# A change to a kernel

A Trainium2 kernel in raw Bass. Each change is traced through the code before it is run; then its result is given, and at the end why.

## The inputs

From the reference program:

~~~python
kernel_name = 'mk_perceiver_d1_seqx_r4_ab7ae9'
~~~

The reference program's inputs, by name, type and shape:

~~~text
x: float32 [1, 128, 256]
ctx_1024: float32 [1, 12544, 256]
L0_xattn_W: float32 [256, 256]
L0_xattn_b: float32 [256]
L0_attn_proj_w: float32 [256, 768]
L0_attn_proj_b: float32 [768]
L0_attn_filter_time: float32 [2, 1, 512, 256]
L0_ffn_norm_g: float32 [256]
L0_ffn_norm_b: float32 [256]
L0_ffn_slot_g: float32 [256]
L0_ffn_slot_b: float32 [256]
L0_ffn_scale: float32 [1]
L0_ffn_slot_embeds: float32 [16, 64, 256]
L0_ffn_Wg: float32 [16, 256, 512]
L0_ffn_bg: float32 [16, 512]
L0_ffn_Wu: float32 [16, 256, 512]
L0_ffn_bu: float32 [16, 512]
L0_ffn_Wd: float32 [16, 512, 256]
L0_ffn_bd: float32 [16, 256]
~~~

## The kernel

This version passes the check below. Parts that the changes do not touch are left out, as marked.

~~~python
import concourse.bass as bass
from concourse import mybir
from contextlib import ExitStack
def perceiver_kernel(nc, x, ctx_in, xattn_W, proj_w, proj_b, filter_time, norm_g, norm_b,
                     scale, slot_embeds, Wg, Wu, Wd, biases, columns, tables, out):
    fp32 = mybir.dt.float32
    fp32r = mybir.dt.float32r
    ALU = mybir.AluOpType
    ACT = mybir.ActivationFunctionType
    AX = mybir.AxisListType
    P = 128
    D = x.shape[2]
    DK = D // P
    KEYS = ctx_in.shape[1]
    TILES = KEYS // P
    GT = 4
    GROUPS = -(-TILES // GT)
    LAST = GROUPS - 1
    LAST_T = TILES - LAST * GT
    RING = 4
    LOOPS = (GROUPS - 5) // RING
    FIRST = 3
    ORDER = filter_time.shape[0]
    E, SL = slot_embeds.shape[0], slot_embeds.shape[1]
    F = Wg.shape[2]
    FC = F // P
    PAIRS = E * SL // P
    SLOTS = E * SL
    WSLOTS = 5
    EARLY = 2
    BSLOTS = 3
# ... lines 32 to 35 left out
    def tiles_of(g):
        return LAST_T if g == LAST else GT
    st = ExitStack()
    with st:
# ... lines 40 to 43 left out
        bank = [st.enter_context(nc.psum_tensor(f"bank{i}", [P, 512], fp32)) for i in range(8)]
        tab = sb("tab", [P, 5, P])
        ident, dft_c, dft_s, inv_c, inv_s = (tab[:, i, :] for i in range(5))
        x_sb = sb("x_sb", [P, D])
        x1 = sb("x1", [P, D])
        x2 = sb("x2", [P, D])
        xh = sb("xh", [P, D])
        xhT = sb("xhT", [P, DK, P])
        xn = sb("xn", [P, D])
        xnT = sb("xnT", [P, DK, P])
# ... lines 54 to 56 left out
        neg_half = sb("neg_half", [P, PAIRS])
        zero = sb("zero", [P, 1])
        col = sb("col", [P, 5, DK])
# ... lines 60 to 62 left out
        pb = sb("pb", [P, 3 * D])
        filt = sb("filt", [P, ORDER, D])
        spec = sb("spec", [P, ORDER, 3, D])
# ... lines 66 to 70 left out
        alpha = sb("alpha", [P, RING])
        s0 = sb("s0", [P, 1])
        lsum = sb("lsum", [P, 1])
        linv = sb("linv", [P, 1])
        O = sb("O", [P, D])
# ... lines 76 to 78 left out
        se_stat = sb("se_stat", [P, PAIRS, 6])
        se_mv = sb("se_mv", [P, PAIRS, 2])
        se_rstd = sb("se_rstd", [P, PAIRS])
        early_gu = sb("early_gu", [P, 2, 2 * EARLY, DK, F])
        early_d = sb("early_d", [P, 2 * EARLY, FC, D])
        bias = sb("bias", [P, BSLOTS, 2 * F + D])
        att = ExitStack()
        prob = sb("prob", [P, 2, GT * P], fp32, att)
        pT_hi = sb("pT_hi", [P, 2, GT * P], fp32r, att)
        pT_lo = sb("pT_lo", [P, 2, GT * P], fp32r, att)
        q_hi = sb("q_hi", [P, DK, P], fp32r, att)
        q_lo = sb("q_lo", [P, DK, P], fp32r, att)
        raw = sb("raw", [P, RING, GT, D], fp32, att)
        c_hi = sb("c_hi", [P, RING, GT, D], fp32r, att)
        c_lo = sb("c_lo", [P, RING, GT, D], fp32r, att)
        cT_hi = sb("cT_hi", [P, 2, DK, GT * P], fp32r, att)
        cT_lo = sb("cT_lo", [P, 2, DK, GT * P], fp32r, att)
# ... lines 96 to 102 left out
        late_gu = [sb(f"late_gu{i}", [P, 2, 2, DK, F], fp32, ffn) for i in range(EARLY, WSLOTS)]
        late_d = [sb(f"late_d{i}", [P, 2, FC, D], fp32, ffn) for i in range(EARLY, WSLOTS)]
        dT = sb("dT", [P, PAIRS, P], fp32, ffn)
# ... lines 106 to 108 left out
        cmax = sb("cmax", [P, PAIRS], fp32, ffn)
        csum = sb("csum", [P, PAIRS], fp32, ffn)
        cinv = sb("cinv", [P, PAIRS], fp32, ffn)
        rmax = sb("rmax", [P, 1], fp32, ffn)
        rs = sb("rs", [P, 4], fp32, ffn)
        conv = ExitStack()
        p_sb = sb("p_sb", [P, 3 * D], fp32, conv)
# ... lines 116 to 130 left out
        ld_wgu = [sem(f"ld_wgu{i}") for i in range(WSLOTS)]
        ld_wd = [sem(f"ld_wd{i}") for i in range(WSLOTS)]
        ld_bias = [sem(f"ld_bias{i}") for i in range(BSLOTS)]
# ... lines 134 to 144 left out
        spec_ps, spec_rdy = sem("spec_ps"), sem("spec_rdy")
        cT_ps, cThi_rdy, cTlo_rdy = sem("cT_ps"), sem("cThi_rdy"), sem("cTlo_rdy")
# ... lines 147 to 149 left out
        pT_ps, pThi_rdy, pTlo_rdy = sem("pT_ps"), sem("pThi_rdy"), sem("pTlo_rdy")
        chi_rdy, chi2_rdy, clo_rdy = sem("chi_rdy"), sem("chi2_rdy"), sem("clo_rdy")
        pv_ps, O_upd, l_upd = sem("pv_ps"), sem("O_upd"), sem("l_upd")
        proj_ps, v_rdy, freq_ps = sem("proj_ps"), sem("v_rdy"), sem("freq_ps")
        prod_rdy, conv_ps = sem("prod_rdy"), sem("conv_ps")
        x2_rdy, z_rdy, zT_ps, xn_rdy, xnT_rdy = (sem("x2_rdy"), sem("z_rdy"), sem("zT_ps"),
                                                 sem("xn_rdy"), sem("xnT_rdy"))
# ... lines 157 to 160 left out
        rmax_rdy, cexp_rdy = sem("rmax_rdy"), sem("cexp_rdy")
# ... lines 162 to 165 left out
        down_ps, eout_rdy, mix_ps, res_rdy = sem("down_ps"), sem("eout_rdy"), sem("mix_ps"), sem("res_rdy")
# ... lines 167 to 174 left out
        def load_bias(eng, p):
            s = p % BSLOTS
            for a in range(2):
                eng.dma_start(bias[a * SL:(a + 1) * SL, s, :],
                              biases[2 * p + a:2 * p + a + 1, :].broadcast_to([SL, 2 * F + D])
                              ).then_inc(ld_bias[s], 16)
# ... lines 181 to 188 left out
        def load_hidden(eng, p):
            for i, w in enumerate((Wg, Wu)):
                eng.dma_start(w_gu(p % WSLOTS, i, 0, 2).rearrange("p e k f -> p (e k) f"),
                              w[2 * p:2 * p + 2, :, :].rearrange("e (k p) f -> p (e k) f", p=P)
                              ).then_inc(ld_wgu[p % WSLOTS], 16)
        def load_down(eng, p):
            eng.dma_start(w_d(p % WSLOTS, 0, 2).rearrange("p e c o -> p (e c) o"),
                          Wd[2 * p:2 * p + 2, :, :].rearrange("e (c p) o -> p (e c) o", p=P)
                          ).then_inc(ld_wd[p % WSLOTS], 16)
        def transpose_xh(pe, n):
            pe.wait_ge(xh_rdy, n + 1)
            for k in range(DK):
                last = nc.tensor.transpose(bank[1][:, k * P:(k + 1) * P], xh[:, k * P:(k + 1) * P], ident)
# ... lines 202 to 204 left out
        def _(sp):
            sp.dma_start(x_sb[:, :], x[0, :, :]).then_inc(ld_x, 16)
            sp.dma_start(W_sb[:, :, :], xattn_W.rearrange("(k p) d -> p k d", p=P)).then_inc(ld_W, 16)
            def load_rows(g):
                sp.dma_start(raw[:, g % RING, 0:tiles_of(g), :], ctx_v[:, g * GT:g * GT + tiles_of(g), :]
# ... lines 210 to 212 left out
            sp.dma_start(filt[:, :, :], filter_time[:, 0, 0:P, :].rearrange("o t d -> t o d")
                         ).then_inc(ld_filt, 16)
            sp.dma_start(tab[:, 1:5, :], tables[:, 1:5, :]).then_inc(ld_tab, 16)
            load_rows(2)
            sp.dma_start(se, slot_embeds.rearrange("(j a) s d -> (a s) j d", a=2)).then_inc(ld_se, 16)
            load_rows(3)
            with sp.Fori(0, FEED) as n:
                for u in range(RING):
                    sp.wait_ge(score_ps, n * RING + (u + 1))
                    sp.wait_ge(clo_rdy, n * RING + (u + 1))
                    sp.dma_start(raw[:, u, :, :], ctx_v[:, bass.ds(n * (RING * GT) + (RING + u) * GT, GT), :]
                                 ).then_inc(ld_raw[u], 16)
                    if u < 2:
                        sp.dma_start(early_gu[:, u, bass.ds(n, 1), :, :].rearrange("p e k f -> p (e k) f"),
                                     (Wg, Wu)[u][bass.ds(n, 1), :, :].rearrange("e (k p) f -> p (e k) f", p=P)
                                     ).then_inc(ld_early, 16)
                    elif u == 2:
                        sp.dma_start(early_d[:, bass.ds(n, 1), :, :].rearrange("p e c o -> p (e c) o"),
                                     Wd[bass.ds(n, 1), :, :].rearrange("e (c p) o -> p (e c) o", p=P)
                                     ).then_inc(ld_early, 16)
            for g in range(RING * (FEED + 1), GROUPS):
                sp.wait_ge(score_ps, g - RING + 1)
                sp.wait_ge(clo_rdy, g - RING + 1)
                load_rows(g)
                if g == RING * (FEED + 1):
                    sp.dma_start(pw[:, :, :], proj_w.rearrange("(k p) e -> p k e", p=P)).then_inc(ld_pw, 16)
                    sp.dma_start(pb[:, :], proj_b.rearrange("(a n) -> a n", a=1).broadcast_to([P, 3 * D])
                                 ).then_inc(ld_pw, 16)
                if g == RING * (FEED + 1) + 1:
                    for i, v in enumerate((norm_g, norm_b)):
                        sp.dma_start(g_row[:, i, :], v.rearrange("(a n) -> a n", a=1).broadcast_to([P, D])
                                     ).then_inc(ld_row, 16)
            for p in range(BSLOTS):
                load_bias(sp, p)
            sp.wait_ge(pv_ps, GROUPS)
# ... lines 248 to 263 stand in the diff
        LT_BANK = (6, 7, 0)
# ... lines 265 to 278 stand in the diff
            for d in range(DK):
                for e in range(DK):
                    last = nc.tensor.transpose(bank[(0, 6)[d]][:, e * P:(e + 1) * P],
                                               W_sb[:, e, d * P:(d + 1) * P], ident)
                last.then_inc(WT_ps, 1)
            transpose_xh(pe, 0)
            def spectrum(o):
                pe.wait_ge(ld_filt, 16)
                pe.wait_ge(ld_tab, 16)
                nc.tensor.matmul(bank[4 + o][:, 0:D], dft_s, filt[:, o, :], start=True, stop=True)
                nc.tensor.matmul(bank[4 + o][:, D:2 * D], dft_c, filt[:, o, :], start=True, stop=True
                                 ).then_inc(spec_ps, 1)
# ... lines 291 to 297 left out
            def transpose_ctx(loop, g, slot):
                pe.wait_ge(ld_raw[slot], raw_count(loop, g))
                for h in range(DK):
                    if loop is not None or g >= 1:
                        pe.wait_ge(cTlo_rdy, twice(loop, 2 * (g - 1) + h + 1))
                    for t in range(tiles_of(g) if loop is None else GT):
                        last = nc.tensor.transpose(bank[h][:, t * P:(t + 1) * P],
                                                   raw[:, slot, t, h * P:(h + 1) * P], ident)
                    last.then_inc(cT_ps, 1)
            def scores(loop, g, n):
# ... lines 308 to 311 left out
                    pe.wait_ge(prob_rdy, times(loop, g - 1))
                r = g % 2
                for h in range(DK):
                    nc.tensor.matmul(bank[2 + r][:, 0:n], q_hi[:, h, :], cT_hi[:, r, h, 0:n],
                                     start=(h == 0), stop=False)
                    nc.tensor.matmul(bank[2 + r][:, 0:n], q_hi[:, h, :], cT_lo[:, r, h, 0:n],
                                     start=False, stop=False)
                    last = nc.tensor.matmul(bank[2 + r][:, 0:n], q_lo[:, h, :], cT_hi[:, r, h, 0:n],
                                            start=False, stop=(h == DK - 1))
                last.then_inc(score_ps, 1)
            def transpose_prob(loop, g, nt):
# ... lines 323 to 330 stand in the diff
                last.then_inc(pT_ps, 1)
            def weigh(loop, g, slot, nt):
                pe.wait_ge(pTlo_rdy, times(loop, g + 1))
                pe.wait_ge(clo_rdy, times(loop, g + 1))
                if loop is not None or g >= 2:
                    pe.wait_ge(O_upd, times(loop, g - 1))
                r = g % 2
                for t in range(nt):
                    ph, pl = pT_hi[:, r, t * P:(t + 1) * P], pT_lo[:, r, t * P:(t + 1) * P]
                    nc.tensor.matmul(bank[6 + r][:, 0:D], ph, c_hi[:, slot, t, :],
                                     start=(t == 0), stop=False)
# ... lines 342 to 345 left out
                last.then_inc(pv_ps, 1)
            def step(loop, i):
                if i + 1 < GROUPS:
                    transpose_ctx(loop, i + 1, (i + 1) % RING)
                if i < GROUPS:
                    scores(loop, i, GT * P if loop is not None else tiles_of(i) * P)
                if 1 <= i <= GROUPS:
                    transpose_prob(loop, i - 1, GT if loop is not None else tiles_of(i - 1))
                if i >= 2:
                    weigh(loop, i - 2, (i - 2) % RING, GT if loop is not None else tiles_of(i - 2))
            transpose_ctx(None, 0, 0)
            pe.wait_ge(exT_rdy, DK)
            for d in range(DK):
                for e in range(DK):
                    nc.tensor.matmul(bank[3][:, d * P:(d + 1) * P], W_sb[:, e, d * P:(d + 1) * P],
                                     exT[:, e, :], start=(e == 0), stop=(e == DK - 1))
            for e in range(DK):
                last = nc.tensor.matmul(bank[3][:, 2 * P:2 * P + 1], exT[:, e, :], col[:, 0, e:e + 1],
                                        start=(e == 0), stop=(e == DK - 1))
# ... lines 365 to 379 stand in the diff
            pe.wait_ge(ld_pw, 32)
            def project(lo, hi, b):
                for k in range(DK):
                    last = nc.tensor.matmul(bank[b][:, 0:hi - lo], xhT[:, k, :], pw[:, k, lo:hi],
                                            start=(k == 0), stop=(k == DK - 1))
                last.then_inc(proj_ps, 1)
            def transpose_slots(n):
                k, half = n // 2, n % 2
                pe.wait_ge(se_rdy, half + 1)
                if n == 3:
                    pe.wait_ge(seT_rdy, 1)
                for j in range(4):
                    last = nc.tensor.transpose(bank[SE_BANK[n]][:, j * P:(j + 1) * P],
# ... lines 393 to 406 stand in the diff
                for half, inv in ((0, inv_s), (1, inv_c)):
                    pe.wait_ge(prod_rdy, 2 * o + half + 1)
                    for part in range(2):
                        last = nc.tensor.matmul(bank[5][:, 0:D], inv, prod[:, half, part * D:(part + 1) * D],
                                                start=(half == 0 and part == 0),
                                                stop=(half == 1 and part == 1))
                last.then_inc(conv_ps, 1)
                transpose_slots((0, 3)[o])
# ... lines 415 to 421 stand in the diff
            pe.wait_ge(seT_rdy, 4)
            def logits(n):
                lo, hi = PIECES[n]
                for k in range(DK):
                    last = nc.tensor.matmul(bank[3 + n][:, 0:(hi - lo) * P], xnT[:, k, :],
                                            seT[:, k, lo * P:hi * P], start=(k == 0), stop=(k == DK - 1))
                last.then_inc(L_ps, 1)
            def transpose_logits(n):
                lo, hi = PIECES[n]
                pe.wait_ge(L_rdy, n + 1)
                for c in range(lo, hi):
                    last = nc.tensor.transpose(bank[LT_BANK[n]][:, (c - lo) * P:(c - lo + 1) * P],
                                               comb[:, c * P:(c + 1) * P], ident)
                last.then_inc(LT_ps, 1)
            def transpose_dispatch(n):
                lo, hi = PIECES[n]
                pe.wait_ge(dT_rdy, n + 1)
                for c in range(lo, hi):
                    last = nc.tensor.transpose(bank[DISP_BANK[n]][:, (c - lo) * P:(c - lo + 1) * P],
                                               dT[:, c, :], ident)
# ... lines 442 to 450 left out
            def combine_transpose(half):
                pe.wait_ge(cexp_rdy, half + 1)
                if half == 1:
                    pe.wait_ge(combT_rdy, 1)
                for j in range(4):
                    c = 4 * half + j
                    last = nc.tensor.transpose(bank[5][:, j * P:(j + 1) * P], comb[:, c * P:(c + 1) * P], ident)
                last.then_inc(combT_ps, 1)
            logits(0)
            keep_busy(2)
# ... lines 461 to 467 left out
            def hidden_of(p, which, b, done):
                s = p % WSLOTS
# ... lines 470 to 479 left out
            def down_of(p):
                s = p % WSLOTS
# ... lines 482 to 484 left out
                if p >= 1:
                    pe.wait_ge(eout_rdy, p)
# ... lines 487 to 492 left out
            def hidden_transpose(p):
# ... lines 494 to 496 left out
                for c in range(FC):
                    last = nc.tensor.transpose(bank[3][:, c * P:(c + 1) * P], hid[:, c * P:(c + 1) * P], ident)
                last.then_inc(hidT_ps, 1)
            def mix_of(p):
                pe.wait_ge(eout_rdy, p + 1)
                if p == 0:
                    pe.wait_ge(combT_rdy, 2)
                last = nc.tensor.matmul(bank[1][:, 0:D], combT[:, p, :], eout[:, :],
                                        start=(p == 0), stop=(p == PAIRS - 1))
                last.then_inc(mix_ps, 1)
            for p in range(PAIRS + 1):
                if p < PAIRS:
# ... lines 509 to 513 left out
                if p <= 1:
                    transpose_dispatch(p + 1)
                if p == 2:
                    pe.wait_ge(slots_rdy, 5)
                    combine_transpose(0)
                if p >= 1:
                    hidden_transpose(p - 1)
                if p < PAIRS:
                    if p >= 2:
                        pe.wait_ge(up_rdy, p - 1)
                    hidden_of(p, 1, UP_BANK[p % 2], up_ps)
                if p <= 1:
# ... lines 526 to 534 stand in the diff
        def _(act):
            act.dma_start(ident, tables[:, 0, :]).then_inc(ld_ident, 16)
            act.dma_start(col[:, :, :], columns).then_inc(ld_col, 16)
            act.dma_start(scale_b[:, :], scale.rearrange("(a n) -> a n", a=1).broadcast_to([P, 1])
                          ).then_inc(ld_scale, 16)
            act.wait_ge(WT_ps, 1)
            nc.scalar.activation(WT[:, 0, :], bank[0][:, 0:D], ACT.Copy).then_inc(WT_rdy, 1)
            act.wait_ge(ld_col, 16)
# ... lines 543 to 550 stand in the diff
            def spectrum(o):
                act.wait_ge(spec_ps, o + 1)
                nc.scalar.activation(spec[:, o, 0:2, :].rearrange("p a d -> p (a d)"), bank[4 + o][:, :], ACT.Copy
# ... lines 554 to 561 stand in the diff
                    nc.scalar.activation(cT_hi[:, g % 2, h, 0:n], bank[h][:, 0:n], ACT.Copy
                                         ).then_inc(cThi_rdy, 1)
            def rows_hi(loop, g, slot, nt):
                act.wait_ge(ld_raw[slot], raw_count(loop, g))
                if loop is not None or g >= RING:
                    act.wait_ge(pv_ps, times(loop, g - RING + 1))
                nc.scalar.activation(c_hi[:, slot, nt // 2:nt, :], raw[:, slot, nt // 2:nt, :], ACT.Copy
                                     ).then_inc(chi2_rdy, 1)
            def prob_hi(loop, g, n):
                act.wait_ge(pT_ps, times(loop, g + 1))
                if g >= 2:
                    act.wait_ge(pv_ps, times(loop, g - 1))
                nc.scalar.activation(pT_hi[:, g % 2, 0:n], bank[4 + g % 2][:, 0:n], ACT.Copy
                                     ).then_inc(pThi_rdy, 1)
            def exps(loop, g, n):
# ... lines 577 to 579 left out
                nc.scalar.activation(prob[:, g % 2, 0:n], bank[2 + g % 2][:, 0:n], ACT.Exp,
                                     bias=ebias[:, g % RING:g % RING + 1],
                                     accum_out=rsum[:, g % RING:g % RING + 1]).then_inc(prob_rdy, 1)
                nc.scalar.activation(alpha[:, g % RING:g % RING + 1],
                                     negm[:, (g - 1) % RING:(g - 1) % RING + 1], ACT.Exp, scale=-1.0,
                                     bias=negm[:, g % RING:g % RING + 1]).then_inc(alpha_rdy, 1)
            def step(loop, i):
                full = loop is not None
                if i + 1 < GROUPS:
                    ctx_hi(loop, i + 1, (GT if full else tiles_of(i + 1)) * P)
                    rows_hi(loop, i + 1, (i + 1) % RING, GT if full else tiles_of(i + 1))
                if 1 <= i <= GROUPS:
# ... lines 592 to 609 stand in the diff
                nc.scalar.activation(seT[:, k, half * 512:(half + 1) * 512], bank[SE_BANK[n]][:, :],
# ... lines 611 to 620 stand in the diff
                act.wait_ge(L_rdy, n)
                nc.scalar.activation(comb[:, lo * P:hi * P], bank[3 + n][:, 0:(hi - lo) * P], ACT.Copy
                                     ).then_inc(L_rdy, 1)
            def exp_dispatch(n):
                lo, hi = PIECES[n]
                act.wait_ge(cmax_rdy, n + 1)
                for c in range(lo, hi):
                    last = nc.scalar.activation(dT[:, c, :], bank[LT_BANK[n]][:, (c - lo) * P:(c - lo + 1) * P],
                                                ACT.Exp, bias=cmax[:, c:c + 1], accum_out=csum[:, c:c + 1])
                last.then_inc(dexp_rdy, 1)
            def copy_slots(n):
                lo, hi = PIECES[n]
                b, at = SLOTS_AT[n][1]
                act.wait_ge(slots_ps, 2 * n + 2)
                nc.scalar.activation(slotsT[:, 1, lo * P:hi * P], bank[b][:, at:at + (hi - lo) * P], ACT.Copy
                                     ).then_inc(slots_rdy, 1)
# ... lines 637 to 641 left out
            def combine_copy(half):
                act.wait_ge(combT_ps, half + 1)
                act.wait_ge(disp_ps, 3)
                nc.scalar.activation(combT[:, 4 * half:4 * half + 4, :].rearrange("p j n -> p (j n)"),
                                     bank[5][:, :], ACT.Copy).then_inc(combT_rdy, 1)
            for p in range(PAIRS):
                act.wait_ge(gate_rdy, p + 1)
                nc.scalar.activation(gate[:, p % 2, :], gate[:, p % 2, :], ACT.Gelu).then_inc(gelu_rdy, 1)
                if p <= 1:
                    copy_slots(p + 1)
                if p == 1:
                    act.wait_ge(rmax_rdy, 1)
                    act.wait_ge(LT_ps, 3)
                    for half in range(2):
                        nc.scalar.activation(comb[:, half * 512:(half + 1) * 512],
                                             comb[:, half * 512:(half + 1) * 512], ACT.Exp, bias=rmax[:, 0:1],
                                             accum_out=rs[:, half:half + 1]).then_inc(cexp_rdy, 1)
# ... lines 659 to 664 left out
                nc.scalar.activation(hidT[:, :, :].rearrange("p c s -> p (c s)"), bank[3][:, :], ACT.Copy
                                     ).then_inc(hidT_rdy, 1)
        @block.gpsimd
        def _(pool):
# ... lines 669 to 675 left out
            def split_ctx(loop, g, slot, nt):
                pool.wait_ge(ld_raw[slot], raw_count(loop, g))
                if loop is not None or g >= RING:
                    pool.wait_ge(pv_ps, times(loop, g - RING + 1))
                nc.gpsimd.tensor_tensor(c_hi[:, slot, 0:nt // 2, :].rearrange("p t d -> p (t d)"),
                                        raw[:, slot, 0:nt // 2, :].rearrange("p t d -> p (t d)"),
                                        zero[:, 0:1].broadcast_to([P, nt // 2 * D]), ALU.add).then_inc(chi_rdy, 1)
# ... lines 683 to 687 left out
            for g in range(RING):
                split_ctx(None, g, g, GT)
            with pool.Fori(0, LOOPS) as n:
                for u in range(RING):
                    split_ctx(n, RING + u, u, GT)
            split_ctx(None, LAST, LAST % RING, LAST_T)
            power(1, se_rstd[:, :], se_mv[:, :, 1], PAIRS)
# ... lines 695 to 697 left out
        def _(dve):
            count = [0]
            def link(ins):
                count[0] += 1
                ins.then_inc(dve_n, 1)
                dve.wait_ge(dve_n, count[0])
            def mean_and_variance(src):
                link(nc.vector.bn_stats(stat6[:, :], src))
                link(nc.vector.bn_aggr(mv[:, :], stat6[:, :]))
            def norm(n, src, dst, done):
                mean_and_variance(src)
                nc.vector.tensor_scalar(mv[:, 1:2], mv[:, 1:2], EPS, None, ALU.add).then_inc(var_rdy, 1)
                dve.wait_ge(rstd_rdy, n + 1)
                nc.vector.tensor_scalar(dst, src, mv[:, 0:1], rstd[:, 0:1], ALU.subtract, ALU.mult
                                        ).then_inc(done, 1)
            nc.vector.memset(O[:, :], 0.0).then_inc(idle_set, 1)
# ... lines 714 to 716 left out
            norm(0, x_sb[:, :], xh[:, :], xh_rdy)
# ... lines 718 to 723 left out
            nc.vector.tensor_scalar(exT[:, 0, :], bank[2][:, 0:P], col[:, 0, 0:1], None, ALU.add
                                    ).then_inc(exT_rdy, 1)
            dve.wait_ge(ld_scale, 16)
            for i in (1, 2):
                last = nc.vector.tensor_scalar(col[:, i, :], col[:, i, :], scale_b[:, 0:1], None, ALU.mult)
            last.then_inc(gs_rdy, 1)
            def slot_stats(tiles):
# ... lines 731 to 733 left out
                link(last)
            def slot_variance():
                for j in range(PAIRS):
                    last = nc.vector.bn_aggr(se_mv[:, j, :], se_stat[:, j, :])
                link(last)
                nc.vector.tensor_scalar(se_mv[:, :, 1], se_mv[:, :, 1], EPS, None, ALU.add).then_inc(var_rdy, 1)
            def slot_norm(half):
                for j in range(4 * half, 4 * half + 4):
                    last = nc.vector.tensor_scalar(se[:, j, :], se[:, j, :], se_mv[:, j, 0:1],
                                                   se_rstd[:, j:j + 1], ALU.subtract, ALU.mult)
                last.then_inc(se_rdy, 1)
            def ctx_lo(loop, g, n):
                for h in range(DK):
                    dve.wait_ge(cThi_rdy, twice(loop, 2 * g + h + 1))
                    nc.vector.tensor_tensor(cT_lo[:, g % 2, h, 0:n], bank[h][:, 0:n],
                                            cT_hi[:, g % 2, h, 0:n].bitcast(fp32), ALU.subtract
                                            ).then_inc(cTlo_rdy, 1)
            def running_max(loop, g, n):
                r = g % RING
                dve.wait_ge(score_ps, times(loop, g + 1))
                nc.vector.tensor_reduce(gmax[:, :], bank[2 + g % 2][:, 0:n], AX.X, ALU.max, negate=True
                                        ).then_inc(gmax_rdy, 1)
                dve.wait_ge(gmax_rdy, times(loop, g + 1))
                nc.vector.scalar_tensor_tensor(out=negm[:, r:r + 1], in0=gmax[:, :], scalar=s0[:, 0:1],
                                               in1=negm[:, (g - 1) % RING:(g - 1) % RING + 1],
                                               op0=ALU.subtract, op1=ALU.min).then_inc(negm_rdy, 1)
                dve.wait_ge(negm_rdy, times(loop, g + 1))
                nc.vector.tensor_tensor(ebias[:, r:r + 1], negm[:, r:r + 1], s0[:, :], ALU.add
                                        ).then_inc(ebias_rdy, 1)
            def prob_lo(loop, g, n):
# ... lines 764 to 776 stand in the diff
                nc.vector.scalar_tensor_tensor(out=O[:, :], in0=O[:, :], scalar=alpha[:, r:r + 1],
                                               in1=bank[6 + g % 2][:, 0:D], op0=ALU.mult, op1=ALU.add
                                               ).then_inc(O_upd, 1)
            def step(loop, i):
                full = loop is not None
                if i + 1 < GROUPS:
                    ctx_lo(loop, i + 1, (GT if full else tiles_of(i + 1)) * P)
                if i < GROUPS:
                    running_max(loop, i, (GT if full else tiles_of(i)) * P)
# ... lines 786 to 798 stand in the diff
                if i < 2:
                    slot_stats(range(4 * i, 4 * i + 4))
                else:
                    slot_variance()
            with dve.Fori(0, LOOPS) as n:
                for u in range(RING):
# ... lines 805 to 815 stand in the diff
            dve.wait_ge(rstd_rdy, 2)
            slot_norm(0)
            dve.wait_ge(ld_pw, 32)
            dve.wait_ge(proj_ps, 1)
            nc.vector.tensor_tensor(vbuf[:, 0, :], bank[2][:, 0:D], pb[:, 0:D], ALU.add).then_inc(v_rdy, 1)
            slot_norm(1)
            for o in range(ORDER):
                dve.wait_ge(freq_ps, o + 1)
                for half in range(2):
                    nc.vector.tensor_tensor(prod[:, half, :], bank[4][:, :],
                                            spec[:, o, half:half + 2, :].rearrange("p a d -> p (a d)"), ALU.mult
# ... lines 827 to 837 stand in the diff
            link(nc.vector.tensor_tensor(x2[:, :], x1[:, :], xn[:, :], ALU.add))
            mean_and_variance(x2[:, :])
            nc.vector.tensor_scalar(mv[:, 1:2], mv[:, 1:2], 1.0 + EPS, EPS * EPS, ALU.mult, ALU.add
                                    ).then_inc(var_rdy, 1)
            dve.wait_ge(rstd_rdy, 4)
            nc.vector.tensor_scalar(xh[:, :], x2[:, :], mv[:, 0:1], rstd[:, 0:1], ALU.subtract, ALU.mult
# ... lines 844 to 849 stand in the diff
                lo, hi = PIECES[n]
                dve.wait_ge(LT_ps, n + 1)
                nc.vector.tensor_reduce(cmax[:, lo:hi],
                                        bank[LT_BANK[n]][:, 0:(hi - lo) * P].rearrange("p (j n) -> p j n", n=P),
                                        AX.X, ALU.max, negate=True).then_inc(cmax_rdy, 1)
            def dispatch_norm(n):
                lo, hi = PIECES[n]
                dve.wait_ge(dexp_rdy, n + 1)
                link(nc.vector.reciprocal(cinv[:, lo:hi], csum[:, lo:hi]))
                nc.vector.tensor_tensor(dT[:, lo:hi, :], dT[:, lo:hi, :],
                                        cinv[:, lo:hi].unsqueeze(2).broadcast_to([P, hi - lo, P]), ALU.mult
                                        ).then_inc(dT_rdy, 1)
# ... lines 862 to 866 left out
            def copy_slots(n):
                lo, hi = PIECES[n]
                b, at = SLOTS_AT[n][0]
                if n == 0:
                    dve.wait_ge(slots_ps, 2)
                    nc.vector.tensor_copy(slotsT[:, :, lo * P:hi * P],
                                          bank[b][:, 0:DK * P].rearrange("p (k s) -> p k s", k=DK)
                                          ).then_inc(slots_rdy, 1)
                else:
                    dve.wait_ge(slots_ps, 2 * n + 1)
                    nc.vector.tensor_copy(slotsT[:, 0, lo * P:hi * P], bank[b][:, at:at + (hi - lo) * P]
                                          ).then_inc(slots_rdy, 1)
# ... lines 879 to 881 left out
            dispatch_norm(0)
            dispatch_copy(0)
            dispatch_max(1)
            copy_slots(0)
            dispatch_max(2)
            dispatch_norm(1)
            for p in range(PAIRS + 1):
                if p < PAIRS:
                    dve.wait_ge(ld_bias[p % BSLOTS], 32 * (p // BSLOTS + 1))
                    dve.wait_ge(gate_ps, p + 1)
                    if p >= 2:
                        dve.wait_ge(hid_rdy, p - 1)
                    nc.vector.tensor_tensor(gate[:, p % 2, :], bank[(6, 7)[p % 2]][:, :],
                                            bias[:, p % BSLOTS, 0:F], ALU.add
                                            ).then_inc(gate_rdy, 1)
                    if p <= 1:
                        dispatch_copy(p + 1)
                    dve.wait_ge(up_ps, p + 1)
                    if p >= 1:
                        dve.wait_ge(hid_rdy, p)
# ... lines 902 to 920 stand in the diff
                        dve.wait_ge(mix_ps, p - 1)
                    nc.vector.tensor_tensor(eout[:, :], bank[4][:, 0:D],
# ... lines 923 to 931 stand in the diff
    t = np.arange(n)[:, None]
    w = 2.0 * np.pi * (np.arange(n)[None, :] + 0.5) / (2 * n)
    c, s = np.cos(t * w), np.sin(t * w)
    return np.stack([np.eye(n), c, s, c.T / n, s.T / n], axis=1).astype(np.float32)
_INS = ['x', 'ctx_1024', 'L0_xattn_W', 'L0_attn_proj_w', 'L0_attn_proj_b', 'L0_attn_filter_time',
        'L0_ffn_norm_g', 'L0_ffn_norm_b', 'L0_ffn_scale', 'L0_ffn_slot_embeds', 'L0_ffn_Wg', 'L0_ffn_Wu', 'L0_ffn_Wd']
def kernel(**inputs):
    import numpy as _np
    import concourse.bacc as _bacc
    from concourse import mybir as _mybir
    from concourse.bass_utils import run_bass_kernel_spmd as _run
    nc = _bacc.Bacc("TRN2", target_bir_lowering=False, num_devices=1)
    arrays, args = {}, []
    def add(name, a):
        arrays[name] = a
        args.append(nc.dram_tensor(name, a.shape, _mybir.dt.from_np(a.dtype), kind="ExternalInput").ap())
    for name in _INS:
        add(f"in_{name}_dram", _np.ascontiguousarray(inputs[name]))
    add("biases_dram", _np.concatenate([_np.asarray(inputs[n]) for n in ('L0_ffn_bg', 'L0_ffn_bu', 'L0_ffn_bd')], 1))
    vectors = [inputs[n] for n in ('L0_xattn_b', 'L0_ffn_slot_g', 'L0_ffn_slot_b', 'L0_ffn_norm_g', 'L0_ffn_norm_b')]
    add("columns_dram", _np.ascontiguousarray(_np.stack(
        [_np.asarray(v).reshape(2, 128).transpose(1, 0) for v in vectors], axis=1)))
    add("tables_dram", spectrum_tables(_np, 128))
# ... lines 955 to 958 left out
~~~

## The check

Each version is built for the chip and then run in the instruction-level simulator with its race detector on. The run must end, and the outputs must be finite and agree with the reference within bounds. A version can fail by a data race, a semaphore race, a deadlock, NaN or inf, wrong values, a read of memory that it has not written, or a refusal by the build. The simulator fills memory that was never written with NaN and refuses most reads of bytes that still belong to an earlier tile.

## Change 1, to the kernel above

~~~diff
--- before.py
+++ after.py
@@ -248,16 +248,24 @@
             for p in range(EARLY, WSLOTS):
                 load_hidden(sp, p)
                 load_down(sp, p)
-            for p in range(WSLOTS, PAIRS):
+            def reload_hidden(p):
                 sp.wait_ge(up_ps, p - WSLOTS + 1)
                 load_hidden(sp, p)
+            def reload_down(p):
                 sp.wait_ge(down_ps, p - WSLOTS + 1)
                 load_down(sp, p)
-                sp.wait_ge(eout_rdy, p - WSLOTS + 1)
-                load_bias(sp, p - WSLOTS + BSLOTS)
-            for p in range(PAIRS - WSLOTS + BSLOTS, PAIRS):
+            def reload_bias(p):
                 sp.wait_ge(eout_rdy, p - BSLOTS + 1)
                 load_bias(sp, p)
+            for p in range(WSLOTS, PAIRS):
+                reload_hidden(p)
+                if p > WSLOTS:
+                    reload_down(p - 1)
+                    reload_bias(p - 1 - WSLOTS + BSLOTS)
+            for p in range(PAIRS - WSLOTS + BSLOTS - 1, PAIRS):
+                reload_bias(p)
+                if p == PAIRS - WSLOTS + BSLOTS - 1:
+                    reload_down(PAIRS - 1)
             sp.wait_ge(res_rdy, 1)
             sp.dma_start(out[0, :, :], x1[:, :]).then_inc(st_out, 16)
             sp.wait_ge(st_out, 16)
@@ -265,14 +273,14 @@
         DISP_BANK = (2, 3, 1)
         SLOTS_AT = (((1, 0), (1, P)), ((4, 0), (5, 0)), ((5, 0), (1, 0)))
         UP_BANK = (2, 0)
-        SE_BANK = (6, 7, 2, 6)
+        SE_BANK = (6, 3, 2, 6)
         @block.tensor
         def _(pe):
-            def keep_busy(n, b=0):
+            def keep_busy(n):
                 for _ in range(n):
-                    nc.tensor.transpose(bank[b][:, 0:P], ident, ident)
+                    nc.tensor.transpose(bank[0][:, 0:P], ident, ident)
             pe.wait_ge(idle_set, 1)
-            for _ in range(5):
+            for _ in range(4):
                 nc.tensor.matmul(bank[7][:, 0:D], O[:, 0:P], O[:, :], start=True, stop=True)
             pe.wait_ge(ld_ident, 16)
             pe.wait_ge(ld_W, 16)
@@ -323,8 +331,6 @@
                 pe.wait_ge(prob_rdy, times(loop, g + 1))
                 if g >= 2:
                     pe.wait_ge(pTlo_rdy, times(loop, g - 1))
-                elif g == 0:
-                    pe.wait_ge(spec_rdy, 4)
                 for t in range(nt):
                     last = nc.tensor.transpose(bank[4 + g % 2][:, t * P:(t + 1) * P],
                                                prob[:, g % 2, t * P:(t + 1) * P], ident)
@@ -365,15 +371,15 @@
             last.then_inc(q_ps, 1)
             for i in range(FIRST):
                 step(None, i)
-                if i == 0:
-                    for o in range(ORDER):
-                        spectrum(o)
             with pe.Fori(0, LOOPS) as n:
                 for u in range(RING):
                     step(n, FIRST + u)
             for i in range(FIRST + RING * LOOPS, GROUPS + 2):
                 step(None, i)
-            keep_busy(12)
+            pe.wait_ge(pTlo_rdy, GROUPS)
+            for o in range(ORDER):
+                spectrum(o)
+            keep_busy(2)
             transpose_xh(pe, 1)
             keep_busy(4)
             pe.wait_ge(xhT_rdy, 2)
@@ -393,14 +399,15 @@
                                                se[:, 4 * half + j, k * P:(k + 1) * P], ident)
                 last.then_inc(seT_ps, 1)
             project(0, D, 2)
-            keep_busy(4)
+            project(D, 2 * D, 3)
+            pe.wait_ge(spec_rdy, 2 * ORDER)
             for o in range(ORDER):
                 pe.wait_ge(v_rdy, o + 1)
                 nc.tensor.matmul(bank[4][:, 0:D], dft_c, vbuf[:, o, :], start=True, stop=True)
                 nc.tensor.matmul(bank[4][:, D:2 * D], dft_s, vbuf[:, o, :], start=True, stop=True
                                  ).then_inc(freq_ps, 1)
                 if o == 0:
-                    project(D, 3 * D, 3)
+                    project(2 * D, 3 * D, 7)
                 else:
                     transpose_slots(1)
                     transpose_slots(2)
@@ -415,7 +422,7 @@
                 keep_busy((4, 20)[o])
             pe.wait_ge(z_rdy, 1)
             for k in range(DK):
-                last = nc.tensor.transpose(bank[1][:, k * P:(k + 1) * P], xh[:, k * P:(k + 1) * P], ident)
+                last = nc.tensor.transpose(bank[(7, 1)[k]][:, k * P:(k + 1) * P], xh[:, k * P:(k + 1) * P], ident)
             last.then_inc(zT_ps, 1)
             keep_busy(4)
             pe.wait_ge(xnT_rdy, DK)
@@ -526,9 +533,11 @@
                     gather(p + 1)
                 if p == 2:
                     combine_transpose(1)
+                if p == PAIRS:
+                    mix_of(p - 2)
                 if p >= 1:
                     down_of(p - 1)
-                if p >= 2:
+                if 2 <= p < PAIRS:
                     mix_of(p - 2)
             mix_of(PAIRS - 1)
         @block.scalar
@@ -543,8 +552,9 @@
             act.wait_ge(exT_ps, 2)
             nc.scalar.activation(exT[:, 1, :], bank[5][:, 0:P], ACT.Identity, bias=col[:, 0, 1:2]
                                  ).then_inc(exT_rdy, 1)
-            act.wait_ge(cT_ps, 1)
-            nc.scalar.activation(cT_hi[:, 0, 0, :], bank[0][:, :], ACT.Copy).then_inc(cThi_rdy, 1)
+            for h in range(DK):
+                act.wait_ge(cT_ps, h + 1)
+                nc.scalar.activation(cT_hi[:, 0, h, :], bank[h][:, :], ACT.Copy).then_inc(cThi_rdy, 1)
             act.wait_ge(q_ps, 1)
             nc.scalar.activation(q_hi[:, :, :].rearrange("p k q -> p (k q)"), bank[3][:, 0:D], ACT.Copy
                                  ).then_inc(qhi_rdy, 1)
@@ -554,8 +564,8 @@
                                      ).then_inc(spec_rdy, 1)
                 nc.scalar.activation(spec[:, o, 2, :], bank[4 + o][:, 0:D], ACT.Copy, scale=-1.0
                                      ).then_inc(spec_rdy, 1)
-            def ctx_hi(loop, g, n, chunks=range(DK)):
-                for h in chunks:
+            def ctx_hi(loop, g, n):
+                for h in range(DK):
                     act.wait_ge(cT_ps, twice(loop, 2 * g + h + 1))
                     if g >= 2:
                         act.wait_ge(score_ps, times(loop, g - 1))
@@ -592,18 +602,16 @@
                     prob_hi(loop, i - 1, (GT if full else tiles_of(i - 1)) * P)
                 if i < GROUPS:
                     exps(loop, i, (GT if full else tiles_of(i)) * P)
-            ctx_hi(None, 0, GT * P, range(1, DK))
             rows_hi(None, 0, 0, GT)
             for i in range(FIRST):
                 step(None, i)
-                if i == 0:
-                    spectrum(0)
-                    spectrum(1)
             with act.Fori(0, LOOPS) as n:
                 for u in range(RING):
                     step(n, FIRST + u)
             for i in range(FIRST + RING * LOOPS, GROUPS + 1):
                 step(None, i)
+            for o in range(ORDER):
+                spectrum(o)
             for n in range(4):
                 act.wait_ge(seT_ps, n + 1)
                 k, half = n // 2, n % 2
@@ -611,10 +619,9 @@
                                      ACT.Identity, scale=col[:, 1, k:k + 1], bias=col[:, 2, k:k + 1]
                                      ).then_inc(seT_rdy, 1)
             act.wait_ge(zT_ps, 1)
-            for k in range(DK):
-                nc.scalar.activation(xnT[:, k, :], bank[1][:, k * P:(k + 1) * P], ACT.Identity,
-                                     scale=col[:, 3, k:k + 1], bias=col[:, 4, k:k + 1]
-                                     ).then_inc(xnT_rdy, 1)
+            k = 1
+            nc.scalar.activation(xnT[:, k, :], bank[1][:, k * P:(k + 1) * P], ACT.Identity,
+                                 scale=col[:, 3, k:k + 1], bias=col[:, 4, k:k + 1]).then_inc(xnT_rdy, 1)
             def copy_logits(n):
                 lo, hi = PIECES[n]
                 act.wait_ge(L_ps, n + 1)
@@ -764,13 +771,15 @@
                 dve.wait_ge(pThi_rdy, times(loop, g + 1))
                 nc.vector.tensor_tensor(pT_lo[:, g % 2, 0:n], bank[4 + g % 2][:, 0:n],
                                         pT_hi[:, g % 2, 0:n].bitcast(fp32), ALU.subtract).then_inc(pTlo_rdy, 1)
-            def update(loop, g):
+            def update_sum(loop, g):
                 r = g % RING
                 dve.wait_ge(alpha_rdy, times(loop, g + 1))
                 if g >= 1:
                     dve.wait_ge(l_upd, times(loop, g))
                 nc.vector.scalar_tensor_tensor(out=lsum[:, :], in0=lsum[:, :], scalar=alpha[:, r:r + 1],
                                                in1=rsum[:, r:r + 1], op0=ALU.mult, op1=ALU.add).then_inc(l_upd, 1)
+            def update_output(loop, g):
+                r = g % RING
                 dve.wait_ge(pv_ps, times(loop, g + 1))
                 if g >= 1:
                     dve.wait_ge(O_upd, times(loop, g))
@@ -786,13 +795,15 @@
                 if 1 <= i <= GROUPS:
                     prob_lo(loop, i - 1, (GT if full else tiles_of(i - 1)) * P)
                 if i >= 2:
-                    update(loop, i - 2)
+                    update_sum(loop, i - 2)
+                    if i - 2 < LAST - 1:
+                        update_output(loop, i - 2)
+            ctx_lo(None, 0, GT * P)
             dve.wait_ge(qhi_rdy, 1)
             nc.vector.tensor_tensor(q_lo[:, :, :].rearrange("p k q -> p (k q)"), bank[3][:, 0:D],
                                     q_hi[:, :, :].rearrange("p k q -> p (k q)").bitcast(fp32), ALU.subtract
                                     ).then_inc(q_rdy, 1)
             nc.vector.tensor_copy(s0[:, :], bank[3][:, 2 * P:2 * P + 1]).then_inc(s0_rdy, 1)
-            ctx_lo(None, 0, GT * P)
             dve.wait_ge(s0_rdy, 1)
             for i in range(FIRST):
                 step(None, i)
@@ -805,11 +816,17 @@
                     step(n, FIRST + u)
             for i in range(FIRST + RING * LOOPS, GROUPS + 2):
                 step(None, i)
+            r = LAST % RING
             dve.wait_ge(l_upd, GROUPS)
-            dve.wait_ge(O_upd, GROUPS)
             link(nc.vector.reciprocal(linv[:, :], lsum[:, :]))
-            link(nc.vector.scalar_tensor_tensor(out=x1[:, :], in0=O[:, :], scalar=linv[:, 0:1], in1=x_sb[:, :],
+            link(nc.vector.tensor_tensor(alpha[:, r:r + 1], alpha[:, r:r + 1], linv[:, :], ALU.mult))
+            update_output(None, LAST - 1)
+            dve.wait_ge(O_upd, LAST)
+            link(nc.vector.scalar_tensor_tensor(out=x1[:, :], in0=O[:, :], scalar=alpha[:, r:r + 1], in1=x_sb[:, :],
                                                 op0=ALU.mult, op1=ALU.add))
+            dve.wait_ge(pv_ps, GROUPS)
+            link(nc.vector.scalar_tensor_tensor(out=x1[:, :], in0=bank[6 + LAST % 2][:, 0:D], scalar=linv[:, 0:1],
+                                                in1=x1[:, :], op0=ALU.mult, op1=ALU.add))
             norm(2, x1[:, :], xh[:, :], xh_rdy)
             dve.wait_ge(xhT_ps, 2)
             nc.vector.tensor_copy(xhT[:, :, :].rearrange("p k t -> p (k t)"), bank[1][:, 0:D]).then_inc(xhT_rdy, 1)
@@ -827,11 +844,14 @@
                                             ).then_inc(prod_rdy, 1)
                 if o == 0:
                     dve.wait_ge(proj_ps, 2)
-                    link(nc.vector.tensor_tensor(p_sb[:, D:3 * D], bank[3][:, :], pb[:, D:3 * D], ALU.add))
+                    link(nc.vector.tensor_tensor(p_sb[:, D:2 * D], bank[3][:, 0:D], pb[:, D:2 * D], ALU.add))
                 dve.wait_ge(conv_ps, o + 1)
                 if o + 1 < ORDER:
                     nc.vector.tensor_tensor(vbuf[:, o + 1, :], bank[5][:, 0:D], p_sb[:, (o + 1) * D:(o + 2) * D],
                                             ALU.mult).then_inc(v_rdy, 1)
+                    dve.wait_ge(proj_ps, 3)
+                    link(nc.vector.tensor_tensor(p_sb[:, 2 * D:3 * D], bank[7][:, 0:D], pb[:, 2 * D:3 * D],
+                                                 ALU.add))
                 else:
                     link(nc.vector.tensor_tensor(xn[:, :], bank[5][:, 0:D], p_sb[:, (o + 1) * D:(o + 2) * D],
                                                  ALU.mult))
@@ -844,6 +864,9 @@
                                     ).then_inc(z_rdy, 1)
             dve.wait_ge(ld_row, 32)
             dve.wait_ge(z_rdy, 1)
+            dve.wait_ge(zT_ps, 1)
+            nc.vector.tensor_scalar(xnT[:, 0, :], bank[7][:, 0:P], col[:, 3, 0:1], col[:, 4, 0:1],
+                                    ALU.mult, ALU.add).then_inc(xnT_rdy, 1)
             link(nc.vector.tensor_tensor(xn[:, :], xh[:, :], g_row[:, 0, :], ALU.mult))
             nc.vector.tensor_tensor(xn[:, :], xn[:, :], g_row[:, 1, :], ALU.add).then_inc(xn_rdy, 1)
             def dispatch_max(n):
@@ -902,19 +925,23 @@
                     nc.vector.tensor_tensor(up[:, :], bank[UP_BANK[p % 2]][:, :],
                                             bias[:, p % BSLOTS, F:2 * F], ALU.add
                                             ).then_inc(up_rdy, 1)
+                    if p == 0:
+                        dispatch_norm(2)
+                        copy_slots(1)
                     dve.wait_ge(up_rdy, p + 1)
                     dve.wait_ge(gelu_rdy, p + 1)
                     if p >= 1:
                         dve.wait_ge(hidT_ps, p)
                     nc.vector.tensor_tensor(hid[:, :], gate[:, p % 2, :], up[:, :], ALU.mult).then_inc(hid_rdy, 1)
-                    if p <= 1:
-                        copy_slots(p + 1)
-                    if p == 0:
-                        dispatch_norm(2)
                     if p == 1:
+                        copy_slots(2)
                         dve.wait_ge(L_rdy, 3)
                         nc.vector.tensor_reduce(rmax[:, :], comb[:, :], AX.X, ALU.max, negate=True
                                                 ).then_inc(rmax_rdy, 1)
+                if p == 2:
+                    dve.wait_ge(cexp_rdy, 2)
+                    link(nc.vector.tensor_tensor(rs[:, 2:3], rs[:, 0:1], rs[:, 1:2], ALU.add))
+                    link(nc.vector.reciprocal(rs[:, 3:4], rs[:, 2:3]))
                 if p >= 1:
                     dve.wait_ge(down_ps, p)
                     if p >= 2:
@@ -923,9 +950,6 @@
                                             bias[:, (p - 1) % BSLOTS, 2 * F:2 * F + D], ALU.add
                                             ).then_inc(eout_rdy, 1)
             dve.wait_ge(mix_ps, PAIRS)
-            dve.wait_ge(cexp_rdy, 2)
-            link(nc.vector.tensor_tensor(rs[:, 2:3], rs[:, 0:1], rs[:, 1:2], ALU.add))
-            link(nc.vector.reciprocal(rs[:, 3:4], rs[:, 2:3]))
             nc.vector.scalar_tensor_tensor(out=x1[:, :], in0=bank[1][:, 0:D], scalar=rs[:, 3:4], in1=x2[:, :],
                                            op0=ALU.mult, op1=ALU.add).then_inc(res_rdy, 1)
 def spectrum_tables(np, n):
~~~

### Trace

1. Hunks in order.
 - SP: weight and bias reloads reordered through `reload_hidden/down/bias`.
 - `SE_BANK[1]` goes from 7 to 3. `keep_busy` loses `b`, and one warm-up matmul goes.
 - `transpose_prob` loses its `spec_rdy` wait.
 - `spectrum` moves after the attention loop (banks 4, 5), behind `pTlo_rdy`.
 - Projection splits into three (banks 2, 3, 7), behind `spec_rdy`.
 - The z transpose splits over banks 7 and 1.
 - `mix_of(6)` goes before `down_of(7)` at p = PAIRS.
 - ACT: both `cT_hi` halves of group 0 come before `q_hi`; `spectrum` moves; one `xnT` half remains.
 - DVE: `update` splits; `ctx_lo(0)` moves earlier; the last output update folds into `x1`; `p_sb` is written in two parts; `xnT[:,0]` is added; `dispatch_norm(2)`, `copy_slots(1)` and the `rs` sums move.

2. SP reloads. `combine_transpose` covers two halves of four columns, so PAIRS = 8, with WSLOTS 5 and BSLOTS 3. The order is: hidden 5 (`up_ps` 1); hidden 6 (`up_ps` 2), down 5 (`down_ps` 1), bias 3 (`eout_rdy` 1); hidden 7 (`up_ps` 3), down 6, bias 4. The second loop runs 5..7: bias 5 (`eout_rdy` 3), down 7 (`down_ps` 3), bias 6, bias 7. Each is loaded once. Can the queue block something it needs? Bias 3 serves the gate of p=3 and sits behind `up_ps` 2, raised at PE p=1. Bias 4 sits behind `up_ps` 3 at p=2. Down 7 needs `down_ps` 3, raised at PE p=3, and is used at p=8. No cycle appears.

3. Start of attention. PE issues `transpose_ctx(None, 0, 0)`, then waits `exT_rdy` and computes q. ACT has already written its exT half when it waits `cT_ps` 1 and 2, so both values arrive without q. DVE `ctx_lo(None, 0, ...)` waits `cThi_rdy` 1 and 2, also raised before ACT waits `q_ps`. Does DVE collide with ACT in a bank? DVE reads `bank[h]` only after ACT's copy of that h has completed, while ACT goes on to bank 1 or bank 3. The removed `ctx_hi(..., range(1, DK))` is replaced by the loop over h, and the count is still 2.

4. Removed `spec_rdy` wait at g = 0. It protected bank 4 from ACT's spectrum copies, and those no longer happen before the loop. Earlier ACT reading of bank 5 for exT is behind `exT_rdy` DK, waited by PE before q.

5. Spectrum after the loop. PE waits `pTlo_rdy` GROUPS. `prob_lo` increments it after waiting `pThi_rdy`, so both ACT's and DVE's reads of banks 4 and 5 are complete. ACT `spectrum(o)` waits `spec_ps` o+1; the increment is on the second matmul, and TensorE matmuls complete in program order by the Trainium skill's PSUM page. PE then waits `spec_rdy` 2*ORDER = 4 (two increments per o) before `freq` writes bank 4 and `conv` writes bank 5. DVE reads `spec` after `freq_ps`, hence behind that wait. `ld_filt` and `ld_tab` are still waited inside `spectrum`, ahead of `dft_c` and `inv`.

6. Split update. Pool covers RING + RING*LOOPS + 1 groups, so GROUPS = 4*LOOPS + 5, and LAST is a multiple of 4: r = 0, bank 6. Inside the Fori, i-2 is 1..4, tested statically against LAST-1; with LOOPS >= 1, LAST >= 8 and 4 < 7 holds, so every looped trip updates. The static tail updates through LAST-2 at step i = LAST. `weigh(LAST)` needs `O_upd` >= LAST-1, which the update of LAST-2 supplies. Does anything still need `O_upd` = GROUPS? The printed DVE wait became `dve.wait_ge(O_upd, LAST)`, and `update_output(None, LAST - 1)` raises it to exactly LAST. ACT lines 577-579 are not shown.

7. Arithmetic of the tail. Formerly (O*alpha + pv)*linv + x. Now alpha*linv is formed under `link`, x1 = O*(alpha*linv) + x_sb, then x1 += bank[6]*linv after `pv_ps` GROUPS. The same value results. alpha[:,0] was last written by ACT for LAST, which `update_sum` waited through `alpha_rdy`. `update_output(LAST-1)` uses slot 3, so the scaled slot 0 does not disturb it. Each instruction has at most one PSUM tensor input.

8. Projections. `project(0,D,2)` and `project(D,2D,3)` follow xhT, hence x1, hence all score reads of banks 2 and 3. Counts of `proj_ps` are 1, 2, 3. DVE waits 2, reads `bank[3][:, 0:D]`, then after vbuf[1] waits 3 and reads bank 7. PE issues the third at o == 0 right after `freq`, without needing v_rdy 2, so DVE cannot starve. Bank 7's last reader was `update_output(LAST-1)`, before xh. `p_sb[:, 2D:3D]` is linked before the xn product.

9. Slot transposes. `transpose_slots(1)` writes bank 3 at o = 1, after `v_rdy` 2. Could DVE still be reading bank 3 for p_sb? That add is linked before the instruction that raises `v_rdy` to 2, so the read is finished. `logits(0)` reuses bank 3 after `seT_rdy` 4. Bank 7 no longer carries a slot tile.

10. z transpose. `(7, 1)[k]`: k=0 goes to bank 7 at 0:P, k=1 to bank 1 at P:2P; the increment on the last covers both. DVE reads `bank[7][:, 0:P]`, ACT reads `bank[1][:, k * P:...]` with k = 1; offsets match. The two engines use separate banks. `xnT_rdy` still totals DK = 2. The DVE read of bank 7 for p_sb was linked before z. Scale column 3 and bias column 4 match the ACT form; both are fp32 pointer scalars. DVE used `col` earlier, though its `ld_col` wait is not shown. `transpose_logits(1)` enters bank 7 only after xnT.

11. PE tail. At p = 8, `mix_of(6)` waits `eout_rdy` 7, raised by DVE p=7 after `down_ps` 7 from PE p=7. `down_of(7)` waits the same value. DVE's `eout` of pair 7 needs `mix_ps` 7, now raised earlier. Mixes stay in order 0..7, so start and stop are unchanged.

12. DVE at p=0. Does `copy_slots(1)` before `hid` close a cycle? It waits `slots_ps` 3 from `gather(1)` at PE p=0, after the up matmul; the dispatch copy it consumes precedes it on DVE. `hidden_transpose` first occurs at p=1, so PE needs no hid there. `dispatch_norm(2)` needs `dexp_rdy` 3, whose input `cmax` was produced before the loop; the calls of `exp_dispatch` are not shown, so the position is not proved. ACT's gelu(0) needs only `gate_rdy` 1, already given.

13. `rs` at p=2. DVE waits `cexp_rdy` 2; ACT raises it at p=1 after `rmax_rdy` 1, which DVE raises at p=1, and `LT_ps` 3. ACT's `copy_slots(2)` needs `gather(2)`, fed by `dT_rdy` 3 from DVE p=0 and the p=1 dispatch copy. Nothing on this path needs DVE p=2 past that point. `rs[:, 3:4]` is linked and has no later writer.

14. `keep_busy` without `b`: every printed call passes one argument. Its bank 0 writes after the loop follow the `pTlo_rdy` wait, and the ctx readers finished before the last scores.

15. Weighing. No fault is established. The riskiest new access is `spectrum` writing banks 4 and 5 just used by probabilities, closed by `pe.wait_ge(pTlo_rdy, GROUPS)` on one side and `pe.wait_ge(spec_rdy, 2 * ORDER)` on the other. What doubt remains lies in the unseen call of `exp_dispatch(2)` and the unseen gather waits. The forecast is a pass.

Verdict before the run: it passes the check (chance of passing: 84 in 100).

### Result

The version passed the check.

## Why change 1 passed

A near version failed with a data race:

~~~text
PsumBankConflict: PSUM bank conflict (core 0): PE WRITE(bank4) and the earlier Activation READ(bank4) both use PSUM bank 4, partitions 0-31, and nothing orders them: the earlier instruction is Activation instruction #158 and engine PE is only synchronized with Activation instructions through #156.
Prior Instruction I-1206 : ACT Activation out=[dt.float32@spec_set+512:[[1536, 128], [1, 256]]] in=[dt.float32@bank4_set:[[512, 128], [1, 256]], 0, -1, 0] func=ActivationFunctionType.Copy  update:S[spec_rdy]++1
[cut]
~~~

From that version to this one:

~~~diff
--- before.py
+++ after.py
@@ -401,4 +401,5 @@
             project(0, D, 2)
             project(D, 2 * D, 3)
+            pe.wait_ge(spec_rdy, 2 * ORDER)
             for o in range(ORDER):
                 pe.wait_ge(v_rdy, o + 1)
~~~

The change moves `spectrum` from the start of attention to after the loop. Its copies out of banks 4 and 5 on ACT now run close to the convolution, whose matmuls reuse those banks. The old guard `pe.wait_ge(spec_rdy, 4)` in `transpose_prob` is removed. Without a new guard, PE's waits between `spectrum` and the first frequency matmul are on `xh_rdy`, `xhT_rdy`, `ld_pw` and `v_rdy`, none of which a printed line ties to the spectrum copies.

The near version shows this. PE writes bank 4 with nothing ordering it after the read by Activation #158, and PE is synchronized only through #156. The message's ACT instruction writes `spec_set+512` from 256 columns of bank 4 with -1, which matches the `scale=-1.0` copy for o = 0. The PE write is likely the first frequency matmul into `bank[4][:, 0:D]`.

The one added line, `pe.wait_ge(spec_rdy, 2 * ORDER)`, covers all copies, since each `spectrum(o)` increments twice. Through `freq_ps` it also orders DVE's reads of `spec`, since no wait in DVE's printed loop is on `spec_rdy`. On the other side, `pe.wait_ge(pTlo_rdy, GROUPS)` keeps PE's spectrum matmuls off the probability readers.

The rule comes from the message and the Trainium skill's PSUM page: two engines on one bank and quadrant need ordering. The simulator pass settles nothing about the chip.

The trace in hindsight. The forecast was right. Step 5 decided it: it found both guards around the moved spectrum and counted `spec_rdy` as two increments per o, and step 15 named this as the riskiest access. The near version's message confirms that the second guard is needed.

One item of step 1 is false: it puts all three projections behind `spec_rdy`, but `project(0, D, 2)` and `project(D, 2 * D, 3)` stand before that wait and only the third, into bank 7, follows it. The forecast did not rest on this, since banks 2 and 3 hold no spectrum.

Step 6 left the unseen ACT lines in `exps` open, and step 12 left the calls of `exp_dispatch` unproved; step 10 noted an unseen `ld_col` wait. The pass settles these for the simulator: no deadlock or race appeared there. It also supports the step 2 and step 11 counts, which rest on printed waits.

To carry over. When a PSUM producer and its reader on another engine are moved later, and the old wait is removed, check that the next writer of the same bank is ordered after the reader's last read there, as by waiting for the reader's increments up to that read; another engine's semaphore serves only if it is raised after a wait that covers that read, as `pTlo_rdy` is raised after `pThi_rdy`.
